# A change to a kernel

A Trainium2 kernel in raw Bass. Each change is traced through the code before it is run; then its result is given, and at the end why.

## The inputs

From the reference program:

~~~python
kernel_name = 'mk_seq_postln_d1_jaxref_r4_8566f2'
~~~

The reference program's inputs, by name, type and shape:

~~~text
L0_attn_q: float32 [4, 2048, 256]
L0_attn_in_proj_weight: float32 [768, 256]
L0_attn_in_proj_bias: float32 [768]
L0_attn_out_w: float32 [256, 256]
L0_attn_out_b: float32 [256]
L0_attn_rel_pe: float32 [129, 16]
L0_ffn_Wr: float32 [8, 256]
L0_ffn_Wqkv: float32 [8, 256, 384]
L0_ffn_Wo: float32 [8, 128, 256]
~~~

## The kernel

This version passes the check below. Parts that the changes do not touch are left out, as marked.

~~~python
from contextlib import ExitStack
import numpy as np
import concourse.bass as bass
from concourse import mybir
F32 = mybir.dt.float32
BF16 = mybir.dt.bfloat16
I32 = mybir.dt.int32
ALU = mybir.AluOpType
ACT = mybir.ActivationFunctionType
AX = mybir.AxisListType
P = 128
B, L, E = 4, 2048, 256
H, D, K = 16, 16, 64
NH = B * H
NT = L // P
# ... lines 16 to 19 left out
CH = 512
NC = L // CH
TC = CH // P
SK_TILE = P * (3 * P + 1)
VW = 32
NE, HP, TOP = 8, 128, L // 8
ROT = 64
XR = E + 2 * ROT
EPS = 1e-5
# ... lines 29 to 44 left out
def attention(nc, q_parts, ka_parts, kb_parts, pe_parts, values, skew, heads_out, pairs=NH):
    with ExitStack() as ctx:
        sb = lambda name, shape, dt: ctx.enter_context(nc.sbuf_tensor("a_" + name, shape, dt))
        ps = lambda name, shape, dt: ctx.enter_context(nc.psum_tensor("a_" + name, shape, dt))
        sem = lambda name: ctx.enter_context(nc.semaphore("a_" + name))
        q_bias = [sb(f"q_bias{j}", [KROWS, L], BF16) for j in range(3)]
        q_stack = [sb(f"q_stack{j}", [P, L], BF16) for j in range(3)]
        ka = [sb(f"ka{j}", [P, LA], BF16) for j in range(3)]
        kb = [sb(f"kb{j}", [P, L], BF16) for j in range(3)]
        pe_stack = sb("pe_stack", [KROWS, RB], BF16)
        v_head = [sb(f"v_head{j}", [P, NT, VW], F32) for j in range(3)]
        bias_rows = sb("bias_rows", [P, NT, RB], F32)
# ... lines 57 to 63 stand in the diff
        neg_shift = sb("neg_shift", [P, NT], F32)
        shift_rows = sb("shift_rows", [2 * TC, NC, P], BF16)
        ident = sb("ident", [P, P], F32)
        ident_b = sb("ident_b", [P, P], BF16)
        ps_a = ps("ps_a", [P, 2 * CH], F32)
        ps_b = ps("ps_b", [P, 2 * CH], F32)
        ps_t = [ps(f"ps_t{j}", [P, CH], F32) for j in range(2)]
        ps_acc = ps("ps_acc", [P, CH], F32)
        ps_misc = ps("ps_misc", [P, CH], F32)
# ... lines 73 to 86 left out
        dve_step = sem("dve_step")
        shift_ready = sem("shift_ready")
        shift_turned = sem("shift_turned")
        shift_kept = sem("shift_kept")
        shift_loaded = [sem(f"shift_loaded{c}") for c in range(NC)]
        win_shifted = sem("win_shifted")
        scores_t = sem("scores_t")
# ... lines 94 to 99 stand in the diff
        def load_queries(eng, dst, s, done):
            row = 0
            for part, many in ((0, 3), (1, 2), (2, 1)):
                src = q_parts[bass.ds(s, 1), part:part + 1, :, :].rearrange("s a d l -> (s a) d l")
                eng.dma_start(dst[row:row + many * D, :], src.broadcast_to([many, D, L])).then_inc(done, 16)
                row += many * D
        def load_keys(eng, dst, parts, s, done):
            row = 0
            for many in (3, 2, 1):
                eng.dma_start(dst[row:row + many * D, :],
                              parts[bass.ds(s, 1), 0:many, :, :].rearrange("s a d l -> (s a d) l")).then_inc(done, 16)
                row += many * D
        @block.sync
        def _(sp):
# ... lines 114 to 117 left out
            for r, n in ((0, 3), (3, 2), (5, 1)):
                sp.dma_start(pe_stack[r * D:(r + n) * D, :], pe_parts[0:n, :, :].rearrange("a d r -> (a d) r")).then_inc(pe_loaded, 16)
            sp.wait_ge(zero_done, 32 * NT)
            load_queries(sp, q_bias[0], 0, qb_loaded[0])
            load_queries(sp, q_bias[1], 1, qb_loaded[1])
            def load_pair(s, j):
                load_queries(sp, q_stack[j], s, loaded[j])
                load_keys(sp, ka[j], ka_parts, s, loaded[j])
                load_keys(sp, kb[j], kb_parts, s, loaded[j])
# ... lines 127 to 136 stand in the diff
                    sp.dma_start(q_stack[j][KROWS + part:KROWS + part + 1, c * CH:(c + 1) * CH],
                                 shift_rows[part * TC:(part + 1) * TC, c, :]).then_inc(shift_loaded[c], 16)
            def turn_window(s, c, first):
                sp.wait_ge(bias_kept, 8 * s + 2 * c + 2)
                t0 = c * TC
                sp.dma_start(skew[t0:t0 + TC, :].rearrange("t (p w) -> p t w", w=3 * P + 1)[:, :, 0:RB],
# ... lines 143 to 153 left out
            def step(s, j, bias=True, pass1=True, pass2=True, before=True, queries=True):
                if bias:
                    if pass2 and before:
                        sp.wait_ge(av_done, NT * (s - 1))
                    load_pair(s + 1, (j + 1) % 3)
                    if pass1 and queries:
                        if pass2:
                            sp.wait_ge(bias_ready, 8 * s)
                        load_queries(sp, q_bias[(j + 2) % 3], s + 2, qb_loaded[(j + 2) % 3])
                if pass2:
                    if before:
                        store_acc(s - 2, NC - 1)
                    store_shift(s - 1, (j - 1) % 3, NC - 1)
                for c in range(NC):
                    if bias:
                        turn_window(s + 1, c, first=not pass1)
                    if c < NC - 1:
                        if pass1:
                            store_shift(s, j, c)
                        if pass2:
                            store_acc(s - 1, c)
            step(-1, 2, pass1=False, pass2=False)
            step(0, 0, pass2=False)
            step(1, 1, before=False)
            with sp.Fori(0, (pairs - 4) // steps) as i:
                for j in range(steps):
                    step(3 * i + 2 + j, (2 + j) % 3)
            step(pairs - 2, (pairs - 2) % 3, queries=False)
            step(pairs - 1, (pairs - 1) % 3, bias=False)
# ... lines 183 to 194 stand in the diff
            for m in (ident, ident_b):
                pool.affine_select(out=m[:, :], in_=m[:, :], compare_op=ALU.not_equal, fill=1.0, base=0,
                                   pattern=[[-1, P]], channel_multiplier=1).then_inc(const_done, 1)
            pool.wait_ge(const_done, 7)
            for j in range(3):
                pool.memset(ka[j][KROWS:P, :], 1.0).then_inc(const_done, 1)
                pool.memset(kb[j][KROWS:P, :], 1.0).then_inc(const_done, 1)
            def chunk_shift(s, j, c):
                pool.wait_ge(shift_ready, NC * s + c + 1)
# ... lines 204 to 220 stand in the diff
                if t >= 2:
                    act.wait_ge(av_done, NT * s + t - 1)
                else:
                    act.wait_ge(av_done, NT * s + t - 1) if not isinstance(s, int) or s > 0 else None
                for k in range(4):
                    act.wait_ge(scores_t, 4 * NT * s + 4 * t + k + 1)
                    act.activation(probs[:, 4 * (t % 2) + k, :], ps_t[k % 2][:, :], ACT.Exp).then_inc(exp_done, 1)
            def keep_bias(s, pair, first=False):
                act.wait_ge(bias_ready, 8 * s + pair + 1)
                if not first:
                    act.wait_ge(skew_written, 16 * (NC * (s - 1) + pair // 2 + 1))
                act.activation(bias_rows[:, 2 * pair:2 * pair + 2, :],
                               ps_misc[:, :].rearrange("p (t r) -> p t r", t=2), ACT.Copy).then_inc(bias_kept, 1)
# ... lines 234 to 241 stand in the diff
                        keep_acc(s - 2, NC - 1)
                    if pass2 and t > 1 and t % TC == 1:
                        keep_acc(s - 1, t // TC - 1)
                    if pass2:
                        exps(s - 1, t)
                    if bias and t % 2 == 0:
                        keep_bias(s + 1, t // 2, first)
            act.wait_ge(zero_done, 32 * NT)
            step(-1, pass2=False, first=True)
            step(0, pass2=False)
            step(1, before=False)
            with act.Fori(0, (pairs - 4) // steps) as i:
                for j in range(steps):
                    step(3 * i + 2 + j)
            step(pairs - 2)
            step(pairs - 1, bias=False)
# ... lines 258 to 260 left out
        def _(dve):
            def small(ins):
                ins.then_inc(dve_step, 1)
            def chunk_parts(s, c):
# ... lines 265 to 268 left out
                dve.wait_ge(dve_step, base + 1)
                small(dve.tensor_copy(max_parts[:, c, 0, :], neg_max[:, ts]))
                dve.wait_ge(dve_step, base + 2)
                small(dve.tensor_tensor(max_parts[:, c, 1, :], neg_max[:, ts], max_parts[:, c, 0, :], ALU.subtract))
                dve.wait_ge(dve_step, base + 3)
                dve.tensor_tensor(neg_shift[:, ts], max_parts[:, c, 0, :], max_parts[:, c, 1, :], ALU.add).then_inc(shift_ready, 1)
# ... lines 275 to 290 left out
            def step(s, j, pass1=True, pass2=True):
                for t in range(NT):
                    if t % TC == 2:
                        c = t // TC
                        if c == 0:
                            if pass2:
                                keep_shift(s - 1, NC - 1)
                        elif pass1:
                            keep_shift(s, c - 1)
                    if pass1:
                        tile_max(s, j, t)
                        if t % TC == TC - 1:
                            chunk_parts(s, t // TC)
# ... lines 304 to 313 left out
        def _(pe):
            def pass1_bank(s, j, t, bank):
                half, out = (half_a, ps_a) if bank < 2 else (half_b, ps_b)
# ... lines 317 to 327 left out
                if bank % 2:
                    last.then_inc(half, 1)
            def pass2_unit(s, j, t, k):
                c, n = t // TC, 4 * (t % TC) + k
                unit = 4 * NT * s + 4 * t + k
                if not (isinstance(s, int) and s == 0 and t == 0 and k < 2):
                    pe.wait_ge(exp_done, unit - 1)
                if t % TC == 0 and k == 0:
                    pe.wait_ge(shift_loaded[c], 32 * (s + 1))
                    pe.wait_ge(win_shifted, NC * s + c + 1)
# ... lines 338 to 340 left out
                at = 0
                while at < TC:
# ... lines 343 to 348 left out
                    to = at + 1
# ... lines 350 to 355 left out
                    at = to
                last.then_inc(scores_t, 1)
            def bias_pair(s, j, pair, n, shifts):
                if pair == 0:
                    pe.wait_ge(qb_loaded[j], 48 * n)
                if not (isinstance(s, int) and s == 0 and pair == 0):
                    pe.wait_ge(bias_kept, 8 * s + pair)
# ... lines 363 to 376 left out
            def step(s, j, fills, bias=True, pass1=True, pass2=True, before=True):
                if pass1:
                    pe.wait_ge(loaded[j], 144 * fills[1])
                for t in range(NT):
                    for k in range(4):
                        if pass2:
                            pass2_unit(s - 1, (j - 1) % 3, t, k)
                        if pass1:
                            pass1_bank(s, j, t, k)
                        if k == 3:
                            small_products(s, j, t, fills, bias, pass1, pass2)
                        if k % 2 and pass2 and t > 0:
                            weigh_half(s - 1, (j - 1) % 3, t - 1, k // 2, fills[0])
                        if k % 2 and pass2 and t == 0 and before:
                            weigh_half(s - 2, (j - 2) % 3, NT - 1, k // 2, None)
# ... lines 392 to 408 left out
            def weigh_half(s, j, t, half, fill):
                c, cols = t // TC, slice(half * CH // 2, (half + 1) * CH // 2)
                if half == 0:
                    pe.wait_ge(exp_done, 4 * NT * s + 4 * t + 4)
                    if t % TC == 0 and not (isinstance(s, int) and s == 0 and c == 0):
                        pe.wait_ge(acc_kept, NC * s + c)
# ... lines 415 to 439 left out
def project(nc, x_t, w_t, b_cols, b_rows, pe_t, q_parts, ka_parts, kb_parts, pe_parts, values):
    with ExitStack() as ctx:
        sb = lambda name, shape, dt: ctx.enter_context(nc.sbuf_tensor("p_" + name, shape, dt))
        ps = lambda name, shape, dt: ctx.enter_context(nc.psum_tensor("p_" + name, shape, dt))
        sem = lambda name: ctx.enter_context(nc.semaphore("p_" + name))
        HALF = P // 2
        GH = P // D
# ... lines 447 to 484 left out
        def _(sp):
            sp.dma_start(w_sb[:, :, :], w_t.rearrange("(h p) n -> p h n", p=P)).then_inc(w_loaded, 16)
            def load_x(b, j):
                sp.dma_start(x_sb[j][:, :, :], x_t[bass.ds(b, 1), :, :].rearrange("b (h p) l -> p (b h) l", p=P)).then_inc(x_loaded[j], 16)
# ... lines 489 to 491 left out
            sp.dma_start(v_bias[:, :], b_rows[2:3, :].broadcast_to([P, E])).then_inc(b_loaded, 16)
# ... lines 493 to 498 left out
            def store_group(b, g):
                sp.wait_ge(third_done, UB * b + NC * (g + 1))
                pair = bass.ds(H * b + GH * g, GH)
                for a in range(PARTS):
                    def put(dst, lo, hi, tensor, at):
                        sp.dma_start(dst[pair, a, :, lo:hi], parts[g][:, a, tensor, at:at + hi - lo]).then_inc(parts_out[g], 16)
# ... lines 505 to 524 left out
        def _(pool):
            for j in range(2):
                pool.memset(v_sb[j][:, :, :, D:D + 1], 1.0).then_inc(v_const, 1)
                pool.memset(v_sb[j][:, :, :, D + 1:VW], 0.0).then_inc(v_const, 1)
            with pool.Fori(0, B) as b:
                for g in range(2):
                    for c in range(NC):
                        pool.wait_ge(second_done, UB * b + NC * g + c + 1)
                        cols = slice(c * CH, (c + 1) * CH)
                        pool.tensor_tensor(parts[g][:, 2, :, cols], rest[c % 2][:, :, :], parts[g][:, 1, :, cols],
                                           ALU.subtract).then_inc(third_done, 1)
# ... lines 536 to 550 left out
        def _(dve):
            dve.wait_ge(b_loaded, 16 * (3 + GH))
            dve.tensor_scalar(unit_bias[:, :, 0], bias_cols[:, 0:2], 0.25, None, ALU.mult).then_inc(biases, 1)
            for side in range(2):
                for g in range(2):
                    dve.tensor_scalar(unit_bias[:, g, 1 + side:2 + side], bias_cols[:, 2 + g:3 + g], pe_ends[:, side:side + 1],
                                      None, ALU.add).then_inc(biases, 1)
            dve.tensor_scalar(pe_win[:, 0:2 * K], pe_sb[:, 0:2 * K], pe_sb[:, 0:1], None, ALU.subtract)
            dve.tensor_scalar(pe_win[:, 2 * K:RB], pe_sb[:, 2 * K:2 * K + 1].broadcast_to([D, RB - 2 * K]), pe_sb[:, 0:1], None,
                              ALU.subtract).then_inc(pe_step, 1)
# ... lines 561 to 563 left out
            dve.tensor_tensor(pe_rest[:, :], pe_win[:, :], pe_p[:, 0, :], ALU.subtract).then_inc(pe_step, 1)
# ... lines 565 to 567 left out
            dve.tensor_tensor(pe_p[:, 2, :], pe_rest[:, :], pe_p[:, 1, :], ALU.subtract).then_inc(pe_step, 2)
            dve.wait_ge(v_const, 4)
            with dve.Fori(0, B // 2) as i:
                for j in range(2):
                    b = 2 * i + j
                    for g in range(2):
# ... lines 574 to 576 left out
                        for c in range(NC):
                            u = UB * b + NC * g + c
                            cols = slice(c * CH, (c + 1) * CH)
                            dve.wait_ge(whole_done, u + 1)
                            dve.tensor_copy(parts[g][:, 0, :, cols], whole[c % 2][:, :, :]).then_inc(first_done, 1)
# ... lines 582 to 589 left out
                            dve.tensor_tensor(rest[c % 2][:, :, :], whole[c % 2][:, :, :], parts[g][:, 0, :, cols],
                                              ALU.subtract).then_inc(rest_done, 1)
                            dve.wait_ge(rest_done, u + 1)
                            dve.tensor_copy(parts[g][:, 1, :, cols], rest[c % 2][:, :, :]).then_inc(second_done, 1)
        @block.tensor
        def _(pe):
            pe.wait_ge(w_loaded, 16)
            with pe.Fori(0, B // 2) as i:
                for j in range(2):
                    b = 2 * i + j
                    pe.wait_ge(x_loaded[j], 16 * (i + 1))
                    for g in range(2):
                        for c in range(NC):
                            u = UB * b + NC * g + c
                            pe.wait_ge(whole_done, u - 1) if g or c else pe.wait_ge(whole_done, u)
                            for k in range(2):
                                pe.matmul(ps_q[c % 2][:, :], w_sb[:, k, g * P:(g + 1) * P],
                                          x_sb[j][:, k, HALF + c * CH:HALF + (c + 1) * CH], start=k == 0, stop=k == 1)
                            for k in range(2):
                                last = pe.matmul(ps_k[c % 2][:, :], w_sb[:, k, E + g * P:E + (g + 1) * P],
                                                 x_sb[j][:, k, c * CH:(c + 1) * CH], start=k == 0, stop=k == 1)
                            last.then_inc(products, 1)
                            pe.wait_ge(v_kept, u - 1) if g or c else pe.wait_ge(v_kept, u)
                            for t in range(2):
                                n = 2 * (NC * g + c) + t
                                for k in range(2):
                                    last = pe.matmul(ps_v[c % 2][:, t, :], x_sb[j][:, k, n * P:(n + 1) * P],
                                                     w_sb[:, k, 2 * E:3 * E], start=k == 0, stop=k == 1)
                            last.then_inc(v_ready, 1)
def merge(nc, heads_in, x_in, wo_t, ob_row, wr_t, turns, recips, x_rows, x_sum, logits_out):
    with ExitStack() as ctx:
        sb = lambda name, shape, dt: ctx.enter_context(nc.sbuf_tensor("m_" + name, shape, dt))
        ps = lambda name, shape, dt: ctx.enter_context(nc.psum_tensor("m_" + name, shape, dt))
# ... lines 623 to 630 stand in the diff
        y = [sb(f"y{j}", [P, TC, E], F32) for j in range(2)]
        x_new = [sb(f"x_new{j}", [P, TC, E], F32) for j in range(2)]
        x_new_t = [sb(f"x_new_t{j}", [P, 2, CH], F32) for j in range(2)]
        wo = sb("wo", [P, 2, E], F32)
        wr = sb("wr", [P, 2, NE], F32)
        ob = sb("ob", [P, E], F32)
        ident = sb("m_ident", [P, P], F32)
        stats = sb("stats", [P, TC, 6], F32)
        mean = sb("mean", [P, TC], F32)
        diff = sb("diff", [P, TC], F32)
        squares = sb("squares", [P, TC], F32)
        var = sb("var", [P, TC], F32)
        rstd = sb("rstd", [P, TC], F32)
        std = sb("std", [P, TC], F32)
        logits = sb("logits", [P, B * NT, NE], F32)
        ps_y = [ps(f"ps_y{j}", [P, TC, E], F32) for j in range(2)]
        ps_xt = ps("ps_xt", [P, 2, CH], F32)
        ps_l = ps("ps_l", [P, B * NT, NE], F32)
        const_done = sem("const_done")
        w_loaded = sem("w_loaded")
        turned = sem("turned")
        in_loaded = [sem(f"in_loaded{j}") for j in range(2)]
# ... lines 653 to 659 stand in the diff
        x_plus = sem("x_plus")
        y_kept = sem("y_kept")
        var_done = sem("var_done")
        std_done = sem("std_done")
        x_done = sem("x_done")
        x_out = [sem(f"x_out{j}") for j in range(2)]
        xt_ready = sem("xt_ready")
        xt_kept = sem("xt_kept")
# ... lines 668 to 711 stand in the diff
            sp.wait_ge(l_out, 16)
        @block.gpsimd
        def _(pool):
            pool.memset(ident[:, :], 0.0).then_inc(const_done, 1)
            pool.wait_ge(const_done, 1)
            pool.affine_select(out=ident[:, :], in_=ident[:, :], compare_op=ALU.not_equal, fill=1.0, base=0,
                               pattern=[[-1, P]], channel_multiplier=1).then_inc(const_done, 1)
            pool.wait_ge(w_loaded, 48)
            with pool.Fori(0, U // 2) as i:
                for j in range(2):
                    u = 2 * i + j
                    pool.wait_ge(in_loaded[j], 16 * LOADS * (i + 1))
                    pool.tensor_tensor(x_old[j][:, :, :], x_old[j][:, :, :],
                                       ob[:, :].rearrange("p (a e) -> p a e", a=1).broadcast_to([P, TC, E]), ALU.add).then_inc(x_plus, 1)
        @block.scalar
        def _(act):
            with act.Fori(0, U // 2) as i:
                for j in range(2):
                    u = 2 * i + j
                    act.wait_ge(var_done, u + 1)
                    act.activation(std[:, :], var[:, :], ACT.Sqrt).then_inc(std_done, 1)
                    act.wait_ge(xt_ready, u + 1)
                    for k in range(2):
                        last = act.activation(x_new_t[j][:, k, :], ps_xt[:, k, :], ACT.Copy)
# ... lines 736 to 818 stand in the diff
        ps = lambda name, shape, dt: ctx.enter_context(nc.psum_tensor("r_" + name, shape, dt))
        sem = lambda name: ctx.enter_context(nc.semaphore("r_" + name))
        BE = B * NE
        BITS = 30
        COLS = [P, B, NT, NE]
# ... lines 824 to 829 left out
        before = sb("before", COLS, F32)
# ... lines 831 to 838 left out
        earlier = sb("earlier", [P, P], BF16)
# ... lines 840 to 853 left out
        step = sem("step")
# ... lines 855 to 863 left out
        def _(sp):
            sp.dma_start(gate[:, :, :, :].rearrange("p b t e -> p (b t e)"), logits_in).then_inc(loaded, 16)
            sp.wait_ge(step, 2 + 2 + 1 + 2 * (NT + 1) + 2 + 2 + 4 + 2 + 4 + 1)
# ... lines 867 to 889 left out
        def _(dve):
            def link(ins):
                chain[0] += 1
                ins.then_inc(step, 1)
                dve.wait_ge(step, chain[0])
# ... lines 895 to 906 left out
            with dve.Fori(0, BITS) as i:
# ... lines 908 to 911 left out
                dve.scalar_tensor_tensor(take[:, :, 0, :], ps_count[:, :, :], TOP - 0.5, bit[:, :, 0, :], ALU.is_ge, ALU.mult).then_inc(search, 1)
# ... lines 913 to 924 left out
            dve.tensor_tensor(chosen[:, :, :, :], order[:, :, :, :], above[:, :, :, :], ALU.add).then_inc(hits, 1)
# ... lines 926 to 930 left out
            part = lambda n: facts[:, :, :, n].rearrange("p (b e) t -> p b t e", b=B)
# ... lines 932 to 936 left out
            with dve.Fori(0, NE) as e:
                for b in range(B):
                    unit = B * e + b
                    if b < 2:
                        dve.wait_ge(gathered, B * e) if b == 0 else dve.wait_ge(gathered, B * e)
                    else:
                        dve.wait_ge(gathered, unit - 1)
# ... lines 944 to 983 left out
def experts(nc, x_rows, x_sum, idx_in, gate_in, wqkv, wo, x_out):
    with ExitStack() as ctx:
        sb = lambda name, shape, dt: ctx.enter_context(nc.sbuf_tensor("e_" + name, shape, dt))
        ps = lambda name, shape, dt: ctx.enter_context(nc.psum_tensor("e_" + name, shape, dt))
        sem = lambda name: ctx.enter_context(nc.semaphore("e_" + name))
        U = B * NE
# ... lines 990 to 998 left out
        ident = sb("ident", [P, P], F32)
# ... lines 1000 to 1019 left out
        ps_xt = ps("ps_xt", [P, 2, TOP], F32)
# ... lines 1021 to 1025 left out
        ps_y = ps("ps_y", [P, 2, E], F32)
# ... lines 1027 to 1030 left out
        xt_ready, xt_kept = sem("xt_ready"), sem("xt_kept")
# ... lines 1032 to 1040 left out
        y_ready, y_kept = sem("y_ready"), sem("y_kept")
# ... lines 1042 to 1045 left out
        def run(eng, stages):
            def at(turn, c):
# ... lines 1048 to 1063 left out
        def _(sp):
# ... lines 1065 to 1068 left out
            sp.dma_start(wo_sb[:, :, :], wo.rearrange("e p n -> p e n")).then_inc(loaded, 16)
        @block.gpsimd
        def _(pool):
            pool.memset(ident[:, :], 0.0).then_inc(const_done, 1)
# ... lines 1073 to 1080 left out
            def gather(u, b, e):
                free(pool, rotated, u - 3)
                pool.tensor_copy(idx[b][:, :], idx_all[:, :, b, bass.ds(e, 1)].rearrange("p h e -> p (h e)")).then_inc(idx_done, 1)
                pool.wait_ge(idx_done, u + 1)
                pool.tensor_tensor(pool_waiter[:, 0:1], ident[0:1, 0:1], ident[0:1, 0:1], ALU.add)
                for h in range(2):
                    pool.indirect_dma_start(xg[b][:, h, :], None, x_rows, bass.IndirectOffsetOnAxis(ap=idx[b][:, h:h + 1], axis=0)).then_inc(got[b], 16)
            def scatter(u, b, e):
                free(pool, added[b], 32 * e)
                pool.tensor_copy(idx_add[b][:, :], idx_all[:, :, b, bass.ds(e, 1)].rearrange("p h e -> p (h e)")).then_inc(idx_add_done, 1)
                pool.wait_ge(y_kept, u + 1)
                pool.wait_ge(idx_add_done, u + 1)
                pool.tensor_tensor(pool_waiter[:, 1:2], ident[0:1, 0:1], ident[0:1, 0:1], ALU.add)
                for h in range(2):
                    pool.indirect_dma_start(x_sum, bass.IndirectOffsetOnAxis(ap=idx_add[b][:, h:h + 1], axis=0), y[b][:, h, :], None,
                                            compute_op=ALU.add).then_inc(added[b], 16)
# ... lines 1097 to 1100 left out
        def _(pe):
            pe.wait_ge(const_done, 5)
            pe.wait_ge(loaded, 80)
            def turn_x(u, b, e):
# ... lines 1105 to 1109 left out
                last.then_inc(xt_ready, 1)
            def qkv(u, b, e):
                pe.wait_ge(xt_kept, u + 1)
# ... lines 1113 to 1144 left out
            def out(u, b, e):
# ... lines 1146 to 1149 left out
                last.then_inc(y_ready, 1)
            run(pe, [(7, out), (6, weigh), (5, turn_probs), (4, scores), (3, turn_qk), (2, qkv), (1, turn_x)])
        @block.scalar
        def _(act):
            def keep_xt(u, b, e):
                act.wait_ge(xt_ready, u + 1)
                free(act, qkv_ready, u - 1)
                act.activation(xg_t[b % 2][:, :, :], ps_xt[:, :, :], ACT.Copy).then_inc(xt_kept, 1)
            def keep_plain(u, b, e):
# ... lines 1159 to 1163 left out
                act.activation(v[b][:, :, :], ps_qkv[:, :, 2 * HP:3 * HP], ACT.Copy).then_inc(plain, 1)
            def keep_qkt(u, b, e):
                act.wait_ge(qkt_ready, u + 1)
                free(act, s_ready, u - 1)
                act.activation(qk_t[b % 2][:, :, :], ps_qkt[:, :, :], ACT.Copy).then_inc(qkt_kept, 1)
# ... lines 1169 to 1176 left out
            def keep_av(u, b, e):
                act.wait_ge(av_ready, u + 1)
                free(act, y_ready, u - 1)
                act.activation(av_t[b % 2][:, :], ps_av[:, :], ACT.Copy).then_inc(av_kept, 1)
            def keep_y(u, b, e):
                act.wait_ge(y_ready, u + 1)
# ... lines 1183 to 1186 left out
                last.then_inc(y_kept, 1)
            run(act, [(7, keep_y), (6, keep_av), (4, softmax), (3, keep_qkt), (2, keep_plain), (1, keep_xt)])
        @block.vector
        def _(dve):
            dve.wait_ge(const_done, 5)
            dve.wait_ge(loaded, 80)
            def rotate(u, b, e):
# ... lines 1194 to 1205 left out
                dve.tensor_tensor(qk[b % 2][:, :, :, HR:ROT], by_cos[:, :, :, HR:ROT], by_sin[:, :, :, 0:HR], ALU.add).then_inc(rotated, 1)
            def mask_scores(u, b, e):
# ... lines 1208 to 1210 left out
                for h in range(2):
                    cols = slice(0, 1) if h == 0 else slice(1, 3)
# ... lines 1213 to 1216 left out
                dve.tensor_scalar(neg_top[b % 2][:, :], top[b % 2][:, :], -SCALE, None, ALU.mult).then_inc(top_done, 1)
# ... lines 1218 to 1221 left out
            def gate(u, b, e):
                dve.wait_ge(prob_done, u + 1)
                free(dve, y_kept, u - 1)
                dve.reciprocal(factor[b % 2][:, :], sums[b][:, :]).then_inc(inv_done, 1)
                dve.wait_ge(inv_done, u + 1)
                dve.tensor_tensor(factor[b % 2][:, :], factor[b % 2][:, :],
                                  gate_all[:, :, b, bass.ds(e, 1)].rearrange("p h e -> p (h e)"), ALU.mult).then_inc(factor_done, 1)
            run(dve, [(6, gate), (5, keep_pt), (4, mask_scores), (2, rotate)])
    final_norm(nc, x_sum, x_out)
def final_norm(nc, x_sum, x_out):
    with ExitStack() as ctx:
        sb = lambda name, shape, dt: ctx.enter_context(nc.sbuf_tensor("f_" + name, shape, dt))
        sem = lambda name: ctx.enter_context(nc.semaphore("f_" + name))
        G = 8
# ... lines 1236 to 1238 left out
        stats = sb("stats", [P, G, 6], F32)
        mean = sb("mean", [P, G], F32)
        diff = sb("diff", [P, G], F32)
        squares = sb("squares", [P, G], F32)
        var = [sb(f"var{j}", [P, G], F32) for j in range(2)]
        std = [sb(f"std{j}", [P, G], F32) for j in range(2)]
        rstd = sb("rstd", [P, G], F32)
        loaded = [sem(f"loaded{j}") for j in range(4)]
        step = sem("step")
        var_done = sem("var_done")
        std_done = sem("std_done")
# ... lines 1250 to 1261 left out
        def _(act):
            for u in range(TURNS):
                act.wait_ge(var_done, u + 1)
                act.activation(std[u % 2][:, :], var[u % 2][:, :], ACT.Sqrt).then_inc(std_done, 1)
# ... lines 1266 to 1270 left out
        def _(dve):
            chain = [0]
            def link(ins):
                chain[0] += 1
                ins.then_inc(step, 1)
                dve.wait_ge(step, chain[0])
            for u in range(TURNS):
# ... lines 1278 to 1287 left out
                dve.tensor_tensor(var[u % 2][:, :], diff[:, :], squares[:, :], ALU.add).then_inc(var_done, 1)
                dve.wait_ge(std_done, u + 1)
# ... lines 1290 to 1292 left out
                for t in range(G):
                    last = dve.tensor_scalar(z[u % 2][:, t, :], x[u % 4][:, t, :], mean[:, t:t + 1], rstd[:, t:t + 1], ALU.subtract, ALU.mult)
                last.then_inc(z_done, 1)
def turn_table():
    half = ROT // 2
    inv_freq = (1.0 / 10000.0 ** (np.arange(half) * 2.0 / ROT)).astype(np.float32)
    angles = np.arange(L, dtype=np.float32)[:, None] * inv_freq
    cos, sin = np.cos(angles), np.sin(angles)
    return np.concatenate([cos, cos, sin, sin], axis=1)
def post_norm_block(nc, x, x_t, w_t, b_cols, b_rows, pe_t, wo_t, ob_row, wr_t, turns, wqkv, wo, x_out):
    dram = lambda name, shape, dt: nc.dram_tensor("between_" + name, shape, dt).ap()
    q_parts = dram("q_parts", (NH, PARTS, D, L), BF16)
    ka_parts = dram("ka_parts", (NH, PARTS, D, LA), BF16)
    kb_parts = dram("kb_parts", (NH, PARTS, D, L), BF16)
# ... lines 1307 to 1313 stand in the diff
    logits = dram("logits", (P, B * NT * NE), F32)
    idx = dram("idx", (P, 2 * B * NE), I32)
    gates = dram("gates", (P, 2 * B * NE), F32)
    project(nc, x_t, w_t, b_cols, b_rows, pe_t, q_parts, ka_parts, kb_parts, pe_parts, values)
    attention(nc, q_parts, ka_parts, kb_parts, pe_parts, values, skew, heads)
    merge(nc, heads, x, wo_t, ob_row, wr_t, turns, recips, x_rows, x_sum, logits)
    route(nc, logits, idx, gates)
    experts(nc, x_rows.rearrange("b t e -> (b t) e"), x_sum.rearrange("b t e -> (b t) e"), idx, gates, wqkv, wo, x_out)
def kernel(**inputs):
# ... lines 1323 to 1343 left out
    x_out = nc.dram_tensor("x_out", (B, L, E), F32, kind="ExternalOutput").ap()
    post_norm_block(nc, *args, x_out)
    return run_bass_kernel_spmd(nc, [arrays], core_ids=[0]).results[0]["x_out"]
~~~

## The check

Each version is built for the chip and then run in the instruction-level simulator with its race detector on. The run must end, and the outputs must be finite and agree with the reference within bounds. A version can fail by a data race, a semaphore race, a deadlock, NaN or inf, wrong values, a read of memory that it has not written, or a refusal by the build. The simulator fills memory that was never written with NaN and refuses most reads of bytes that still belong to an earlier tile.

## Change 1, to the kernel above

~~~diff
--- before.py
+++ after.py
@@ -57,7 +57,9 @@
         bias_win = sb("bias_win", [P, NT, RB], F32)
         s_win = [sb(f"s_win{j}", [P, NT, RB], F32) for j in range(3)]
         probs = sb("probs", [P, 8, CH], F32)
-        acc_out = sb("acc_out", [P, 2, CH], F32)
+        acc = sb("acc", [P, 2, 4, CH], F32)
+        heads = sb("heads", [D + 1, 2, CH], F32)
+        zeros = sb("zeros", [P, CH], F32)
         maxima = sb("maxima", [P, NT, 3], F32)
         neg_max = sb("neg_max", [P, NT], F32)
         max_parts = sb("max_parts", [P, NC, 2, TC], BF16)
@@ -94,6 +96,8 @@
         exp_done = sem("exp_done")
         av_done = sem("av_done")
         acc_kept = sem("acc_kept")
+        acc_step = sem("acc_step")
+        acc_summed = sem("acc_summed")
         acc_stored = [sem(f"acc_stored{j}") for j in range(2)]
         block = ctx.enter_context(nc.Block())
         steps = 3
@@ -127,10 +131,9 @@
                 sp.dma_start(v_head[j][:, :, :], values[bass.ds(s, 1), :, :].rearrange(
                     "s p (n w) -> (s p) n w", w=VW)).then_inc(v_loaded[j], 16)
             def store_acc(s, c):
-                sp.wait_ge(acc_kept, NC * s + c + 1)
-                for g in range(4):
-                    sp.dma_start(heads_out[bass.ds(s, 1), g, :, c * CH:(c + 1) * CH].rearrange("s r l -> (s r) l"),
-                                 acc_out[32 * g:32 * g + D + 1, c % 2, :]).then_inc(acc_stored[c % 2], 16)
+                sp.wait_ge(acc_summed, NC * s + c + 1)
+                sp.dma_start(heads_out[bass.ds(s, 1), :, c * CH:(c + 1) * CH].rearrange("s r l -> (s r) l"),
+                             heads[:, c % 2, :]).then_inc(acc_stored[c % 2], 16)
             def store_shift(s, j, c):
                 sp.wait_ge(shift_kept, NC * s + c + 1)
                 for part in range(2):
@@ -183,12 +186,13 @@
             step(pairs, pairs % 3, bias=False, pass1=False)
             store_acc(pairs - 1, NC - 1)
             for j in range(2):
-                sp.wait_ge(acc_stored[j], 64 * (NC // 2) * pairs)
+                sp.wait_ge(acc_stored[j], 16 * (NC // 2) * pairs)
         @block.gpsimd
         def _(pool):
             pool.memset(ident[:, :], 0.0).then_inc(const_done, 1)
             pool.memset(ident_b[:, :], 0.0).then_inc(const_done, 1)
             pool.memset(bias_rows[:, :, :], 0.0).then_inc(const_done, 1)
+            pool.memset(zeros[:, :], 0.0)
             pool.memset(bias_win[:, 0, 0:P // 2], 0.0).then_inc(const_done, 1)
             pool.memset(bias_win[:, NT - 1, RB - P // 2:RB], 0.0).then_inc(const_done, 1)
             pool.wait_ge(const_done, 5)
@@ -204,17 +208,35 @@
                 ts = slice(c * TC, (c + 1) * TC)
                 shift = neg_shift[:, ts].rearrange("p (t w) -> p t w", w=1).broadcast_to([P, TC, RB])
                 pool.tensor_tensor(s_win[j][:, ts, :], s_win[j][:, ts, :], shift, ALU.add).then_inc(win_shifted, 1)
-            for c in range(NC):
-                chunk_shift(0, 0, c)
-            for c in range(NC):
-                chunk_shift(1, 1, c)
+            def sum_quarters(s, c):
+                n, rows = NC * s + c, slice(0, D + 1)
+                pool.wait_ge(acc_kept, n + 1)
+                for g in range(1, 4):
+                    part = slice(32 * g, 32 * g + D + 1)
+                    last = pool.tensor_tensor(acc[rows, c % 2, g, :], acc[part, c % 2, 0, :], zeros[part, :], ALU.add)
+                last.then_inc(acc_step, 1)
+                pool.wait_ge(acc_step, 2 * n + 1)
+                pool.tensor_tensor(acc[rows, c % 2, 0:2, :], acc[rows, c % 2, 0:2, :], acc[rows, c % 2, 2:4, :],
+                                   ALU.add).then_inc(acc_step, 1)
+                pool.wait_ge(acc_step, 2 * n + 2)
+                if not (isinstance(s, int) and s == 0 and c < 2):
+                    pool.wait_ge(acc_stored[c % 2], 16 * (2 * s + c // 2))
+                pool.tensor_tensor(heads[:, c % 2, :], acc[rows, c % 2, 0, :], acc[rows, c % 2, 1, :], ALU.add).then_inc(acc_summed, 1)
+            def step(s, j, pass1=True, pass2=True, before=True):
+                for c in range(NC):
+                    if pass2 and (c > 0 or before):
+                        sum_quarters(s - 1, c - 1) if c else sum_quarters(s - 2, NC - 1)
+                    if pass1:
+                        chunk_shift(s, j, c)
+            step(0, 0, pass2=False)
+            step(1, 1, before=False)
             with pool.Fori(0, (pairs - 4) // steps) as i:
                 for j in range(steps):
-                    for c in range(NC):
-                        chunk_shift(3 * i + 2 + j, (2 + j) % 3, c)
-            for s in (pairs - 2, pairs - 1):
-                for c in range(NC):
-                    chunk_shift(s, s % 3, c)
+                    step(3 * i + 2 + j, (2 + j) % 3)
+            step(pairs - 2, (pairs - 2) % 3)
+            step(pairs - 1, (pairs - 1) % 3)
+            step(pairs, pairs % 3, pass1=False)
+            sum_quarters(pairs - 1, NC - 1)
         @block.scalar
         def _(act):
             def exps(s, t):
@@ -234,8 +256,8 @@
             def keep_acc(s, c):
                 act.wait_ge(av_done, NT * s + TC * (c + 1))
                 if not (isinstance(s, int) and s == 0 and c < 2):
-                    act.wait_ge(acc_stored[c % 2], 64 * (2 * s + c // 2))
-                act.activation(acc_out[:, c % 2, :], ps_acc[:, :], ACT.Copy).then_inc(acc_kept, 1)
+                    act.wait_ge(acc_summed, NC * s + c - 1)
+                act.activation(acc[:, c % 2, 0, :], ps_acc[:, :], ACT.Copy).then_inc(acc_kept, 1)
             def step(s, bias=True, pass2=True, before=True, first=False):
                 for t in range(NT):
                     if pass2 and t == 1 and before:
@@ -623,8 +645,8 @@
         sem = lambda name: ctx.enter_context(nc.semaphore("m_" + name))
         GH = P // D
         U = B * NC
-        num = [sb(f"num{j}", [P, 2, 4, CH], F32) for j in range(2)]
-        den = sb("den", [P, B, 4, L // GH], F32)
+        num = [sb(f"num{j}", [P, 2, CH], F32) for j in range(2)]
+        den = sb("den", [P, B, L // GH], F32)
         inv = [sb(f"inv{j}", [P, 2, CH], F32) for j in range(2)]
         x_old = [sb(f"x_old{j}", [P, TC, E], F32) for j in range(2)]
         attn = [sb(f"attn{j}", [P, 2, CH], F32) for j in range(2)]
@@ -653,7 +675,6 @@
         den_loaded = sem("den_loaded")
         den_step = sem("den_step")
         inv_out = sem("inv_out")
-        num_sum = sem("num_sum")
         dve_step = sem("dve_step")
         attn_done = sem("attn_done")
         y_ready = sem("y_ready")
@@ -668,44 +689,55 @@
         l_ready = sem("l_ready")
         l_kept = sem("l_kept")
         l_out = sem("l_out")
-        LOADS = 11
+        LOADS = 5
         block = ctx.enter_context(nc.Block())
         @block.sync
         def _(sp):
             sp.dma_start(wo[:, :, :], wo_t.rearrange("(h p) n -> p h n", p=P)).then_inc(w_loaded, 16)
             sp.dma_start(wr[:, :, :], wr_t.rearrange("(h p) n -> p h n", p=P)).then_inc(w_loaded, 16)
             sp.dma_start(ob[:, :], ob_row.broadcast_to([P, E])).then_inc(w_loaded, 16)
-            def load(b, c, j):
+            def load_heads(b, c, j):
                 cols = slice(c * CH, (c + 1) * CH)
                 for half in range(2):
                     pair = bass.ds(b * H + half * GH, GH)
-                    for g in range(4):
-                        sp.dma_start(num[j][:, half, g, :], heads_in[pair, g, 0:D, cols]).then_inc(in_loaded[j], 16)
+                    sp.dma_start(num[j][:, half, :], heads_in[pair, 0:D, cols]).then_inc(in_loaded[j], 16)
                     sp.dma_start(inv[j][:, half, :], recips[pair, cols].rearrange("h (a l) -> h a l", a=1).broadcast_to([GH, D, CH])).then_inc(in_loaded[j], 16)
-                sp.dma_start(x_old[j][:, :, :], x_in[bass.ds(b, 1), cols, :].rearrange("b (t p) e -> p (b t) e", p=P)).then_inc(in_loaded[j], 16)
+            def load_x(b, c, j):
+                sp.dma_start(x_old[j][:, :, :], x_in[bass.ds(b, 1), c * CH:(c + 1) * CH, :].rearrange(
+                    "b (t p) e -> p (b t) e", p=P)).then_inc(in_loaded[j], 16)
             def store(b, c, j):
                 sp.wait_ge(x_done, NC * b + c + 1)
                 rows = slice(c * CH, (c + 1) * CH)
                 for dst in (x_rows[bass.ds(b, 1), rows, 0:E], x_sum[bass.ds(b, 1), rows, :]):
                     sp.dma_start(dst.rearrange("b (t p) e -> p (b t) e", p=P), x_new[j][:, :, :]).then_inc(x_out[j], 16)
+            def chunk(b, c, last=False):
+                to = (b if c < 2 else b + 1, (c + 2) % NC, c % 2)
+                more = c < 2 or not last
+                if more:
+                    sp.wait_ge(attn_done, NC * b + c + 1)
+                    load_heads(*to)
+                    sp.wait_ge(y_kept, NC * b + c + 1)
+                    load_x(*to)
+                store(b, c, c % 2)
             for b in range(B):
-                for g in range(4):
-                    sp.dma_start(den[:, b, g, :], heads_in[b * H:(b + 1) * H, g, D, :].rearrange("h (a l) -> h a l", a=GH)).then_inc(den_loaded, 16)
+                sp.dma_start(den[:, b, :], heads_in[b * H:(b + 1) * H, D, :].rearrange("h (a l) -> h a l", a=GH)).then_inc(den_loaded, 16)
+            sp.wait_ge(den_step, 1)
             for b in range(B):
-                sp.wait_ge(den_step, 3)
-                sp.dma_start(recips[b * H:(b + 1) * H, :].rearrange("h (a l) -> (h a) l", a=GH), den[:, b, 0, :]).then_inc(inv_out, 16)
+                sp.dma_start(recips[b * H:(b + 1) * H, :].rearrange("h (a l) -> (h a) l", a=GH), den[:, b, :]).then_inc(inv_out, 16)
+            load_x(0, 0, 0)
+            load_x(0, 1, 1)
             sp.wait_ge(inv_out, 16 * B)
-            load(0, 0, 0)
-            load(0, 1, 1)
+            load_heads(0, 0, 0)
+            load_heads(0, 1, 1)
             for b in range(B):
                 sp.dma_start(x_rows[b, :, E:XR], turns).then_inc(turned, 16)
-            with sp.Fori(0, B) as b:
+            with sp.Fori(0, B - 1) as b:
                 for c in range(NC):
-                    store(b, c, c % 2)
-                    load(b if c < 2 else (b + 1) % B, (c + 2) % NC, c % 2)
+                    chunk(b, c)
+            for c in range(NC):
+                chunk(B - 1, c, last=True)
             for j in range(2):
                 sp.wait_ge(x_out[j], 32 * U // 2)
-                sp.wait_ge(in_loaded[j], 16 * LOADS * (U // 2 + 1))
             sp.wait_ge(turned, 16 * B)
             sp.wait_ge(l_kept, 1)
             sp.dma_start(logits_out, logits[:, :, :].rearrange("p t e -> p (t e)")).then_inc(l_out, 16)
@@ -736,83 +768,97 @@
                     last.then_inc(xt_kept, 1)
         @block.vector
         def _(dve):
-            dve.wait_ge(den_loaded, 16 * 4 * B)
-            for g in (0, 2):
-                last = dve.tensor_tensor(den[:, :, g, :], den[:, :, g, :], den[:, :, g + 1, :], ALU.add)
-            last.then_inc(den_step, 1)
-            dve.wait_ge(den_step, 1)
-            dve.tensor_tensor(den[:, :, 0, :], den[:, :, 0, :], den[:, :, 2, :], ALU.add).then_inc(den_step, 1)
-            dve.wait_ge(den_step, 2)
-            dve.reciprocal(den[:, :, 0, :], den[:, :, 0, :]).then_inc(den_step, 1)
-            with dve.Fori(0, U // 2) as i:
+            dve.wait_ge(den_loaded, 16 * B)
+            dve.reciprocal(den[:, :, :], den[:, :, :]).then_inc(den_step, 1)
+            def normalize(i, j):
+                dve.wait_ge(in_loaded[j], 16 * LOADS * (i + 1))
+                dve.tensor_tensor(attn[j][:, :, :], num[j][:, :, :], inv[j][:, :, :], ALU.mult).then_inc(attn_done, 1)
+            def layer_norm(i, j):
+                u = 2 * i + j
+                dve.wait_ge(y_ready, u + 1)
+                dve.wait_ge(x_plus, u + 1)
+                dve.tensor_tensor(y[j][:, :, :], ps_y[j][:, :, :], x_old[j][:, :, :], ALU.add).then_inc(y_kept, 1)
+                dve.wait_ge(y_kept, u + 1)
+                for t in range(TC):
+                    last = dve.bn_stats(stats[:, t, :], y[j][:, t, :])
+                last.then_inc(dve_step, 1)
+                dve.wait_ge(dve_step, 4 * u + 1)
+                dve.tensor_tensor(mean[:, :], stats[:, :, 1], stats[:, :, 4], ALU.add)
+                dve.tensor_tensor(squares[:, :], stats[:, :, 2], stats[:, :, 5], ALU.add)
+                dve.tensor_tensor(diff[:, :], stats[:, :, 1], stats[:, :, 4], ALU.subtract).then_inc(dve_step, 1)
+                dve.wait_ge(dve_step, 4 * u + 2)
+                dve.scalar_tensor_tensor(diff[:, :], diff[:, :], 0.25, diff[:, :], ALU.mult, ALU.mult)
+                dve.tensor_scalar(squares[:, :], squares[:, :], 1.0 / E, EPS, ALU.mult, ALU.add)
+                dve.tensor_scalar(mean[:, :], mean[:, :], 0.5, None, ALU.mult).then_inc(dve_step, 1)
+                dve.wait_ge(dve_step, 4 * u + 3)
+                dve.tensor_tensor(var[:, :], diff[:, :], squares[:, :], ALU.add).then_inc(var_done, 1)
+                dve.wait_ge(std_done, u + 1)
+                dve.reciprocal(rstd[:, :], std[:, :]).then_inc(dve_step, 1)
+                dve.wait_ge(dve_step, 4 * u + 4)
+                if not isinstance(u, int) or u > 1:
+                    dve.wait_ge(x_out[j], 32 * i)
+                if not isinstance(u, int) or u > 1:
+                    dve.wait_ge(xt_ready, u - 1)
+                for t in range(TC):
+                    last = dve.tensor_scalar(x_new[j][:, t, :], y[j][:, t, :], mean[:, t:t + 1], rstd[:, t:t + 1], ALU.subtract, ALU.mult)
+                last.then_inc(x_done, 1)
+            normalize(0, 0)
+            for j in range(2):
+                normalize(j, 1 - j)
+                layer_norm(0, j)
+            with dve.Fori(1, U // 2 - 1) as i:
                 for j in range(2):
-                    u = 2 * i + j
-                    dve.wait_ge(in_loaded[j], 16 * LOADS * (i + 1))
-                    for g in (0, 2):
-                        last = dve.tensor_tensor(num[j][:, :, g, :], num[j][:, :, g, :], num[j][:, :, g + 1, :], ALU.add)
-                    last.then_inc(num_sum, 1)
-                    dve.wait_ge(num_sum, u + 1)
-                    dve.tensor_tensor(num[j][:, :, 0, :], num[j][:, :, 0, :], num[j][:, :, 2, :], ALU.add).then_inc(dve_step, 1)
-                    dve.wait_ge(dve_step, 5 * u + 1)
-                    dve.tensor_tensor(attn[j][:, :, :], num[j][:, :, 0, :], inv[j][:, :, :], ALU.mult).then_inc(attn_done, 1)
-                    dve.wait_ge(y_ready, u + 1)
-                    dve.wait_ge(x_plus, u + 1)
-                    dve.tensor_tensor(y[j][:, :, :], ps_y[j][:, :, :], x_old[j][:, :, :], ALU.add).then_inc(y_kept, 1)
-                    dve.wait_ge(y_kept, u + 1)
-                    for t in range(TC):
-                        last = dve.bn_stats(stats[:, t, :], y[j][:, t, :])
-                    last.then_inc(dve_step, 1)
-                    dve.wait_ge(dve_step, 5 * u + 2)
-                    dve.tensor_tensor(mean[:, :], stats[:, :, 1], stats[:, :, 4], ALU.add)
-                    dve.tensor_tensor(squares[:, :], stats[:, :, 2], stats[:, :, 5], ALU.add)
-                    dve.tensor_tensor(diff[:, :], stats[:, :, 1], stats[:, :, 4], ALU.subtract).then_inc(dve_step, 1)
-                    dve.wait_ge(dve_step, 5 * u + 3)
-                    dve.scalar_tensor_tensor(diff[:, :], diff[:, :], 0.25, diff[:, :], ALU.mult, ALU.mult)
-                    dve.tensor_scalar(squares[:, :], squares[:, :], 1.0 / E, EPS, ALU.mult, ALU.add)
-                    dve.tensor_scalar(mean[:, :], mean[:, :], 0.5, None, ALU.mult).then_inc(dve_step, 1)
-                    dve.wait_ge(dve_step, 5 * u + 4)
-                    dve.tensor_tensor(var[:, :], diff[:, :], squares[:, :], ALU.add).then_inc(var_done, 1)
-                    dve.wait_ge(std_done, u + 1)
-                    dve.reciprocal(rstd[:, :], std[:, :]).then_inc(dve_step, 1)
-                    dve.wait_ge(dve_step, 5 * u + 5)
-                    dve.wait_ge(x_out[j], 32 * i)
-                    if j:
-                        dve.wait_ge(xt_ready, u - 1)
-                    else:
-                        dve.wait_ge(xt_ready, u)
-                    for t in range(TC):
-                        last = dve.tensor_scalar(x_new[j][:, t, :], y[j][:, t, :], mean[:, t:t + 1], rstd[:, t:t + 1], ALU.subtract, ALU.mult)
-                    last.then_inc(x_done, 1)
+                    normalize(i + j, 1 - j)
+                    layer_norm(i, j)
+            normalize(U // 2 - 1, 1)
+            layer_norm(U // 2 - 1, 0)
+            layer_norm(U // 2 - 1, 1)
             dve.wait_ge(l_ready, U)
             dve.tensor_copy(logits[:, :, :], ps_l[:, :, :]).then_inc(l_kept, 1)
         @block.tensor
         def _(pe):
             pe.wait_ge(const_done, 2)
             pe.wait_ge(w_loaded, 48)
-            with pe.Fori(0, U // 2) as i:
+            def project_out(i, j):
+                u = 2 * i + j
+                pe.wait_ge(attn_done, u + 1)
+                if not isinstance(u, int) or u > 1:
+                    pe.wait_ge(y_kept, u - 1)
+                for t in range(TC):
+                    for k in range(2):
+                        last = pe.matmul(ps_y[j][:, t, :], attn[j][:, k, t * P:(t + 1) * P], wo[:, k, :], start=k == 0, stop=k == 1)
+                last.then_inc(y_ready, 1)
+            def turn_rows(i, j):
+                u = 2 * i + j
+                pe.wait_ge(x_done, u + 1)
+                if not isinstance(u, int) or u > 0:
+                    pe.wait_ge(xt_kept, u)
+                for t in range(TC):
+                    for k in range(2):
+                        last = pe.transpose(ps_xt[:, k, t * P:(t + 1) * P], x_new[j][:, t, k * P:(k + 1) * P], ident[:, :])
+                last.then_inc(xt_ready, 1)
+            def router_logits(i, j):
+                u = 2 * i + j
+                pe.wait_ge(xt_kept, u + 1)
+                for t in range(TC):
+                    at = bass.ds(TC * u + t, 1) if not isinstance(u, int) else slice(TC * u + t, TC * u + t + 1)
+                    for k in range(2):
+                        last = pe.matmul(ps_l[:, at, :], x_new_t[j][:, k, t * P:(t + 1) * P], wr[:, k, :],
+                                         start=k == 0, stop=k == 1)
+                last.then_inc(l_ready, 1)
+            def unit(i, j, more=True):
+                if more:
+                    project_out(i + j, 1 - j)
+                turn_rows(i, j)
+                router_logits(i, j)
+            project_out(0, 0)
+            for j in range(2):
+                unit(0, j)
+            with pe.Fori(1, U // 2 - 1) as i:
                 for j in range(2):
-                    u = 2 * i + j
-                    pe.wait_ge(attn_done, u + 1)
-                    if j:
-                        pe.wait_ge(y_kept, u - 1)
-                    else:
-                        pe.wait_ge(y_kept, u)
-                    for t in range(TC):
-                        for k in range(2):
-                            last = pe.matmul(ps_y[j][:, t, :], attn[j][:, k, t * P:(t + 1) * P], wo[:, k, :], start=k == 0, stop=k == 1)
-                    last.then_inc(y_ready, 1)
-                    pe.wait_ge(x_done, u + 1)
-                    pe.wait_ge(xt_kept, u)
-                    for t in range(TC):
-                        for k in range(2):
-                            last = pe.transpose(ps_xt[:, k, t * P:(t + 1) * P], x_new[j][:, t, k * P:(k + 1) * P], ident[:, :])
-                    last.then_inc(xt_ready, 1)
-                    pe.wait_ge(xt_kept, u + 1)
-                    for t in range(TC):
-                        for k in range(2):
-                            last = pe.matmul(ps_l[:, bass.ds(TC * u + t, 1), :], x_new_t[j][:, k, t * P:(t + 1) * P], wr[:, k, :],
-                                             start=k == 0, stop=k == 1)
-                    last.then_inc(l_ready, 1)
+                    unit(i, j)
+            unit(U // 2 - 1, 0)
+            unit(U // 2 - 1, 1, more=False)
 def route(nc, logits_in, idx_out, gate_out):
     with ExitStack() as ctx:
         sb = lambda name, shape, dt: ctx.enter_context(nc.sbuf_tensor("r_" + name, shape, dt))
@@ -1307,7 +1353,7 @@
     pe_parts = dram("pe_parts", (PARTS, D, RB), BF16)
     values = dram("values", (NH, P, NT * VW), F32)
     skew = dram("skew", (NT, SK_TILE), F32)
-    heads = dram("heads", (NH, NC, D + 1, L), F32)
+    heads = dram("heads", (NH, D + 1, L), F32)
     recips = dram("recips", (NH, L), F32)
     x_rows = dram("x_rows", (B, L, XR), F32)
     x_sum = dram("x_sum", (B, L, E), F32)
~~~

### Trace

**1. Hunks in order.**
- a. `acc_out` becomes `acc` [P,2,4,CH], `heads` [17,2,CH] and `zeros` [P,CH], all F32 in SBUF.
- b. New semaphores `acc_step`, `acc_summed`.
- c. `store_acc` waits on `acc_summed` and issues one DMA from `heads` (16 on `acc_stored`).
- d. Final `acc_stored` wait drops from 64 to 16 per store.
- e. `pool.memset(zeros[:, :], 0.0)` is added without `then_inc`.
- f. Pool gets `sum_quarters` and a `step` that interleaves it with `chunk_shift`.
- g. `keep_acc` waits on `acc_summed` and writes `acc[:, c % 2, 0, :]`.
- h. merge: `num` and `den` lose the axis of 4; `num_sum` goes; `LOADS = 5`.
- i. merge SP: `load_heads`, `load_x`, `chunk`, peeled last batch.
- j. merge DVE: `normalize` runs one unit ahead of `layer_norm`.
- k. merge PE: `project_out` runs one unit ahead.
- l. DRAM `heads` becomes (NH, 17, L).

**2. SBUF space in attention.** Bytes per partition: `q_bias`, `q_stack`, `kb` 12288 each; `ka` 6·LA, about 13000 (LA is left out). `ps_misc` holds two tiles of RB in 512 columns, so RB = 256. Then `bias_rows` and `bias_win` take 16384 each, `s_win` 49152, `probs` 16384, `v_head` 6144, `pe_stack` 512, small tiles about 2200. New: `acc` 16384, `heads` 4096, `zeros` 2048, against 4096 removed. The total is about 180 KB, well under the roughly 208 KiB usable.

**3. Operand legality in `sum_quarters`.** All operands are SBUF, so Pool touches no PSUM. For g = 1, 2, 3 both inputs, `acc[part, c % 2, 0, :]` and `zeros[part, :]`, start at partition 32, 64, 96 and span 17 partitions. The two inputs share a start; the output starts at 0. The writes go to slots 1 to 3 and the reads come from slot 0, so nothing overlaps. Whether a Pool output may start in another quadrant than its inputs, the Trainium skill does not say; this stays an open risk of refusal.

**4. Who writes `zeros` before the first read?** Only the memset of hunk e, which increments nothing. The first read is in `sum_quarters(0, 0)`, reached in `step(1, 1, before=False)` at c = 1. The Trainium skill, GPSIMD Engine Reference, states that consecutive Pool instructions are no barrier between the cores, so program order alone is not enough; a completion wait is needed. The two memsets that follow it each carry `then_inc(const_done, 1)`, and `pool.wait_ge(const_done, 5)` needs all five incrementing memsets. The first of the two, `bias_win[:, 0, 0:P // 2]`, covers all 128 partitions. By the same page, each core starts an instruction once its share of the previous one is finished, and an instruction completes when all eight cores have their writes landed. Its completion therefore lies after every core's share of the `zeros` memset. The count of 5 is unchanged, and so is 7. The wait on 5 closes the question for the hardware; that it is the memset's neighbour that carries the increment remains a residual risk with the detector.

**5. Chain inside `sum_quarters`, n = 4s + c.** Each call adds 2 to `acc_step`: waits 2n+1 and 2n+2 give 1, 2 for n = 0 and 511, 512 for n = 255. Calls run in order of n: `step(1)` does (0,0..2), `step(2)` does (0,3), (1,0..2), `step(64)` does (62,3), (63,0..2), and the tail does (63,3). The three shifted copies write slots 1 to 3, which the sum of n−2 read; waits on `acc_step` and later calls lie between, and slot 1's last reader increments `acc_summed`, with call n−1's waits following it on the queue. The sum is (q0+q2)+(q1+q3), all four quarters. `heads[:, c % 2]` is rewritten after `acc_stored[c % 2] >= 16 * (2 * s + c // 2)`: for (0,2) 16, for (1,0) 32, which equals the number of earlier stores on that slot. One DMA per slot is in flight. Final count 16·2·64 = 2048 matches 128 stores.

**6. `keep_acc` against Pool.** It overwrites slot 0 of buffer c % 2, last read by sum n−2, which completes at `acc_summed` = n−1. The wait is `NC * s + c - 1`: 1 for (0,2), 3 for (1,0). Exact.

**7. Deadlock in attention?** Pool in step s, c = 0 waits for `keep_acc(s - 2, 3)`, issued by ACT at t = 1 of its step s. That needs `av_done`, whose exps of (s−2, 15) belong to step s−1, and PE passes `pass2_unit(s - 1, t=0)`, which needs `win_shifted` of (s−1, 0), done in Pool's step s−1. For c ≥ 1, `keep_acc(s - 1, c - 1)` comes at t = 4c+1 and needs `win_shifted` (s−1, c); for c = 3 that was Pool's last act of step s−1, already past. `acc_stored` for n needs SP's `store_acc` of n−2, issued earlier than the store of n, behind waits on `bias_kept` and `shift_kept` of earlier tiles. `chunk_shift(s, c)` is first needed in step s+1. No cycle appears in the printed lines.

**8. merge loads, U = 16.** Each unit issues 4 DMAs in `load_heads` and 1 in `load_x`: 80 = 16·5. Unit u+2's heads wait for `attn_done` u+1, so `normalize(u)` has passed its wait and read `num`, `inv`. Can those increments satisfy Pool's wait `80 * (i + 1)` for unit u? DVE has already passed the same value with only unit u's loads issued, so the value is reached before any new increment is issued, and Pool cannot pass early. `load_x` waits for `y_kept` u+1, which follows `x_plus` u+1, so `x_old[j]` is free. Loads cover units 0 to 15; `last=True` skips c = 2, 3. `to` for b = 2, c = 2 gives (3, 0, 0), in range.

**9. merge DVE order.** `normalize(0,0)`, `normalize(0,1)`, LN0, `normalize(1,0)`, LN1; loop i = 1..6 gives units 2i+1, 2i+2; then 15, LN14, LN15. `attn_done` counts units in order. `attn[j]` for u+2 is written after LN(u), which waited on `y_ready` u+1, so PE has read it. `dve_step` is 4 per unit. `x_new[j]` waits for `x_out[j] >= 32 * i` and `xt_ready >= u - 1`, the transposes of u−2. `den` [128, 4, 256] matches 16 heads × 8 pieces of 256; `recips` waits on `den_step` 1, `load_heads` on `inv_out` 64.

**10. merge PE and cycles.** `ps_y[j]` is rewritten after `y_kept >= u - 1`, the read by u−2. PE order: po(u+1), turn(u), logits(u). po(u+1) needs `normalize(u+1)`, which precedes LN(u) on DVE. `normalize(u+2)` follows LN(u) and needs SP's loads in chunk u, gated by `y_kept` u+1 and by store(u−1), both met. ACT runs Sqrt(u) before waiting on `xt_ready` u+1; turn(u) needs `x_done` u+1 and `xt_kept` u, which logits(u−1) has already waited for. `x_new_t[j]` is rewritten after `xt_ready` u+1, whose matmuls follow logits(u−2) in PE program order. The removed final `in_loaded` wait is replaced by DVE consuming every load.

**11. Weighing.** No certain fault was found. The riskiest new access is the read of `zeros[part, :]`, whose memset has no increment; `pool.wait_ge(const_done, 5)` over the following all-partition memset closes it. Next are the Pool lag on `in_loaded` and the partition-shifted Pool output. The forecast is a pass, with a data race on `zeros` as the likeliest alternative.

Verdict before the run: it passes the check (chance of passing: 62 in 100).

### Result

The version failed with a data race.

~~~text
RaceCondition: Serialization hazard (Pool instruction with Q7 core 2 reading SBUF partitions 32-47 then Pool instruction with Q7 core 0 reading SBUF partitions 32-47): the earlier instruction is Pool instruction #64 and engine Pool is only synchronized with Pool instructions through #61 when the current instruction issues; two Q7 cores both reading, or both writing, the same 16 SBUF partitions at the same time can corrupt data and hang the Pool engine (seen on trn2 hardware). Make the Pool engine wait for the earlier instruction's completion before it issues the current one.
Earlier instruction:
I-1718 :  PL TensorTensor wait:S[a_shift_ready]>=5 out=[dt.float32@a_s_win1_set:[[4096, 128], [1, 1024]]] in=[dt.float32@a_s_win1_set:[[4096, 128], [1, 1024]], dt.float32@a_neg_shift_set:[[16, 128], [1, 4], [0, 256]]] op=AluOpType.add  update:S[a_win_shifted]++1
Current instruction:
I-1720 :  PL TensorTensor wait:S[a_acc_kept]>=1 out=[dt.float32@a_acc_set+512:[[4096, 17], [1, 512]]] in=[dt.float32@a_acc_set+131072:[[4096, 17], [1, 512]], dt.float32@a_zeros_set+16384:[[512, 17], [1, 512]]] op=AluOpType.add 
~~~

## Trying a fix

The hazard lies between two reads. The earlier instruction, I-1718 with `a_shift_ready` >= 5, is `chunk_shift(1, 1, 0)` over 128 partitions: core 2 reads 32-47. The current one, I-1720 with `a_acc_kept` >= 1, is the g = 1 add of `sum_quarters(0, 0)`: its inputs start at partition 32, so core 0 reads 32-47. `acc_kept` comes through PE and ACT and proves only earlier shifts. Counting #64 as that shift, #61 is `chunk_shift(0, 0, 1)`. The change set this off with `acc[part, c % 2, 0, :]` and `zeros[part, :]`. Every g meets it after a shift. Pool must wait on `win_shifted` first. Inside `chunk_shift` the count is always `NC * s + c + 1`; derived from n in `sum_quarters` it would exceed the total in the tail. The later full-width shifts are already guarded by `acc_step`.

~~~diff
--- before.py
+++ after.py
@@ -209,4 +209,5 @@
                 shift = neg_shift[:, ts].rearrange("p (t w) -> p t w", w=1).broadcast_to([P, TC, RB])
                 pool.tensor_tensor(s_win[j][:, ts, :], s_win[j][:, ts, :], shift, ALU.add).then_inc(win_shifted, 1)
+                pool.wait_ge(win_shifted, NC * s + c + 1)
             def sum_quarters(s, c):
                 n, rows = NC * s + c, slice(0, D + 1)
~~~

Each shift now completes before Pool issues a quarter copy, so cores 2, 4 and 6 have finished with the partitions core 0 will read. Counts run from 1 to 256, each reached by the shift just issued, so the wait cannot deadlock. In the tail, consecutive sums use the same cores on partitions 0-16 and on the shifted ranges that they read. No space is added. The remaining risk is a fault hidden so far, in the acc chain or in the rewritten merge. Chance of passing: 80 in 100.

The patched version passed the check.

The passing run confirms that ordering each `chunk_shift` before the next quarter copy removes the hazard; the patched version was not run on a chip. The patch cures the fault and keeps the whole change. It gives up the overlap of each shift with the Pool instruction after it. The four waits of `step(0, 0, pass2=False)` are more order than needed, since no copy precedes the wait of `chunk_shift(1, 1, 0)`. The printed lines show no other place to mend.

## Why change 1 failed

The rule that decides comes from the message: two Q7 cores may not both read, or both write, the same 16 partitions at the same time. It goes by partitions and cores, so different tensors do not help. Before the change, the loops of `chunk_shift` calls had no copy between them: each covered all 128 partitions, so every core kept to its own 16. The message reports possible corruption and hangs on trn2.

The trace in hindsight. Step 3 saw the shift, "The two inputs share a start; the output starts at 0", but filed it as "an open risk of refusal". It concluded "nothing overlaps" by comparing bytes only, and did not ask which core reads partitions 32-47.

Step 4 cited the statement that consecutive Pool instructions are no barrier, but applied it to `zeros` alone. Step 5 followed the waits and counts of `sum_quarters` itself (`acc_step`, `acc_stored`, `acc_summed`). Step 7 placed `chunk_shift` in the order for deadlock only. The printed `step` puts the `chunk_shift` of the previous c just before the first copy, and the printed Pool lines of the failing version do not wait on `win_shifted`, so the unordered neighbour was visible in the code.

Step 11 ranked the risks wrongly. The `zeros` memset without an increment and the Pool wait on `in_loaded` both stand unchanged in the patched version, which passed.

To carry over. When a change adds or moves a Pool instruction, count the Q7 cores from the start partition of each operand, and work out which core reads and which core writes each 16-partition block. Then check that Pool waits for the completion of earlier Pool instructions in which another core reads the partitions that this one reads, or writes the partitions that this one writes, even in other tensors.
